# A change to a kernel

A Trainium2 kernel in Tile for eight cores. Each change is traced through the code before it is run; then its result is given, and at the end why.

## The inputs

From the reference program:

~~~python
kernel_name = 'mk_prb_d1_jaxref_r4_f7141c'
~~~

The reference program's inputs, by name, type and shape, before any split over the cores:

~~~text
L0_attn_input_tensor: bfloat16 [8, 512, 256]
L0_attn_ln_gamma: bfloat16 [256]
L0_attn_ln_beta: bfloat16 [256]
L0_attn_W_in: bfloat16 [256, 1160]
L0_attn_b_in: bfloat16 [1160]
L0_attn_A_log: bfloat16 [8]
L0_attn_D_skip: bfloat16 [8]
L0_attn_dt_bias: bfloat16 [8]
L0_attn_W_out: bfloat16 [512, 256]
L0_attn_b_out: bfloat16 [256]
L0_ffn_Wq: bfloat16 [256, 256]
L0_ffn_bq: bfloat16 [256]
L0_ffn_Wk: bfloat16 [256, 256]
L0_ffn_bk: bfloat16 [256]
L0_ffn_Wv: bfloat16 [256, 256]
L0_ffn_bv: bfloat16 [256]
L0_ffn_Wo: bfloat16 [256, 256]
L0_ffn_bo: bfloat16 [256]
L0_ffn_router_w: bfloat16 [256, 1]
L0_ffn_router_b: bfloat16 [1]
L0_ffn_W1: bfloat16 [4, 256, 1024]
L0_ffn_b1: bfloat16 [4, 1024]
L0_ffn_W2: bfloat16 [4, 1024, 256]
L0_ffn_b2: bfloat16 [4, 256]
L0_ffn_ln1_g: bfloat16 [256]
L0_ffn_ln1_b: bfloat16 [256]
L0_ffn_ln2_g: bfloat16 [256]
L0_ffn_ln2_b: bfloat16 [256]
~~~

## The kernel

This version passes the check below. Parts that the changes do not touch are left out, as marked.

~~~python
from concourse import bass, mybir
from concourse.bass import MemoryType
from concourse.libnrt import PhysicalAddress, physical_to_logical_core_id
from concourse.replica_groups import get_dma_mask_from_physical
BF = mybir.dt.bfloat16
F32 = mybir.dt.float32
F16 = mybir.dt.float16
I32 = mybir.dt.int32
ACT = mybir.ActivationFunctionType
OP = mybir.AluOpType
AX = mybir.AxisListType
EPS = 1e-5
def input_shard_spec():
    return {"L0_attn_input_tensor": (("core_a", "core_b", "hbm"), None, None)}
def bc(ap, dim, n):
    s = list(ap.shape)
    return ap.unsqueeze(dim).broadcast_to(s[:dim] + [n] + s[dim:])
def to_rank0(arm):
    rank = arm.logical % 8
    chip = arm.pa.phys - arm.pa.phys % 8
    (dst,) = [c for c in range(chip, chip + 8) if physical_to_logical_core_id(c, arm.node_id_4) == arm.logical - rank]
    pa = PhysicalAddress.from_phys(dst, node_id=arm.node_id_4)
    return rank, pa, (0xFFFF if rank == 0 else get_dma_mask_from_physical(arm.pa.phys, dst))
def kernel(tc, ins, outs):
    nc = tc.nc
    V, S, T, G = nc.vector, nc.scalar, nc.tensor, nc.gpsimd
    A = {k[8:]: v for k, v in ins.items() if k.startswith("L0_attn_")}
    F = {k[7:]: v for k, v in ins.items() if k.startswith("L0_ffn_")}
    x_in = A["input_tensor"]
    pid = nc.partition_id(engines=[mybir.EngineType.SP, mybir.EngineType.Pool])
    import contextlib
    es = contextlib.ExitStack()
# ... lines 33 to 38 stand in the diff
        def ct(shape, dt, name):
            return cst.tile(shape, dt, name=name, tag=name)
        def at(shape, dt, name):
            return pha.tile(shape, dt, name=name, tag=name)
        x_sb = ct([128, 4, 256], BF, "x_sb")
        def load_w(name, src, eng, kd, n):
            t = (at if name in ("win", "wq", "wkk", "wv", "wout") else ct)([128, kd, n], BF, name)
            eng.dma_start(out=t[:], in_=src.rearrange("(k p) n -> p k n", p=128))
            return t
        vr = ct([16, 128], BF, "vr")
        def row(r, src, n):
            nc.sync.dma_start(out=vr[r:r + n, :], in_=src.rearrange("(r c) -> r c", c=128))
        def bcast(name, src, n):
            t = ct([128, n], BF, name)
            nc.sync.dma_start(out=t[:], in_=bc(src, 0, 128))
            return t
        for tb in range(4):
            (nc.sync if tb % 2 == 0 else nc.scalar).dma_start(out=x_sb[:, tb, :], in_=x_in[0, tb * 128:(tb + 1) * 128, :])
        wq = load_w("wq", F["Wq"][:, :], nc.scalar, 2, 256)
        wkk = load_w("wkk", F["Wk"][:, :], nc.scalar, 2, 256)
        row(0, A["ln_gamma"][:], 2)
        row(2, A["ln_beta"][:], 2)
        row(6, F["bq"][:], 2)
        row(8, F["bk"][:], 2)
        row(10, F["bv"][:], 2)
        win = at([128, 2, 1160], BF, "win")
        nc.sync.dma_start(out=win[:, :, 1024:1160], in_=A["W_in"][:, 1024:1160].rearrange("(k p) n -> p k n", p=128))
        row(4, A["b_in"][1024:1152], 1)
# ... lines 67 to 86 left out
        b1l_b = bcast("b1l_b", F["ln1_b"][:], 256)
# ... lines 88 to 91 left out
        b2r = ct([128, 1024], BF, "b2r")
        V.memset(b2r[:], 0.0)
        nc.sync.dma_start(out=b2r[0:1, :], in_=F["b2"].rearrange("e n -> (e n)").unsqueeze(0))
        w1 = ct([128, 4, 2, 1024], BF, "w1")
        w2 = ct([128, 4, 8, 256], BF, "w2")
        for e in range(4):
            nc.sync.dma_start(out=w1[:, e], in_=F["W1"][e].rearrange("(k p) n -> p k n", p=128))
            nc.sync.dma_start(out=w2[:, e], in_=F["W2"][e].rearrange("(k p) n -> p k n", p=128))
        S.preload_act_table_set("natural_log_exp_and_others")
        one_bf = ct([128, 128], BF, "one_bf")
        V.memset(one_bf[:], 1.0)
        warm = ct([128, 512], BF, "warm")
        V.memset(warm[:], 1.0)
        one_h = ct([128, 128], F16, "one_h")
        V.memset(one_h[:], 1.0)
        ident = ct([128, 128], BF, "ident")
        G.affine_select(out=ident[:], in_=one_bf[:], pattern=[[-1, 128]], compare_op=OP.is_equal, fill=0.0, base=0, channel_multiplier=1)
        row0 = ct([128, 128], BF, "row0")
        G.affine_select(out=row0[:], in_=one_bf[:], pattern=[[0, 128]], compare_op=OP.is_ge, fill=0.0, base=0, channel_multiplier=-1)
        row1 = ct([128, 128], BF, "row1")
        G.affine_select(out=row1[:], in_=one_bf[:], pattern=[[0, 128]], compare_op=OP.is_ge, fill=0.0, base=1, channel_multiplier=-1)
        tri_bf = ct([128, 128], BF, "tri_bf")
        G.affine_select(out=tri_bf[:], in_=one_bf[:], pattern=[[1, 128]], compare_op=OP.is_ge, fill=0.0, base=0, channel_multiplier=-1)
        tri_h = ct([128, 128], F16, "tri_h")
        G.affine_select(out=tri_h[:], in_=one_h[:], pattern=[[1, 128]], compare_op=OP.is_ge, fill=0.0, base=0, channel_multiplier=-1)
        u_h = ct([128, 128], F16, "u_h")
        G.affine_select(out=u_h[:], in_=one_h[:], pattern=[[-1, 128]], compare_op=OP.is_gt, fill=0.0, base=0, channel_multiplier=1)
        hm = ct([128, 8], F32, "hm")
# ... lines 120 to 125 stand in the diff
            st = ct([128, n, 6], F32, name + "st")
            mv = ct([128, n, 2], F32, name + "mv")
            for i in range(n):
                V.bn_stats(out=st[:, i, :], in_=src(i))
            for i in range(n):
                V.bn_aggr(out=mv[:, i, :], in_=st[:, i, :])
            return mv
        psA = es_a.enter_context(tc.tile_pool(name="psA", bufs=3, space=MemoryType.PSUM))
        psS = es_a.enter_context(tc.tile_pool(name="psS", bufs=2, space=MemoryType.PSUM))
        psO = es_a.enter_context(tc.tile_pool(name="psO", bufs=1, space=MemoryType.PSUM))
        def pA(dt=F32, n=512):
            return psA.tile([128, n], dt, name="pA", tag="pA")
        wm = psS.tile([128, 4, 256], F32, name="sc", tag="sc")
        for i in range(14):
            T.matmul(wm[:, 0:2, :], lhsT=one_bf[:], rhs=warm[:], start=True, stop=True)
        mv = ln_stats(lambda i: x_sb[:, i, :], "x", 4)
        rs = ct([128, 8], F32, "rs")
        ve = ct([128, 8], F32, "ve")
        V.tensor_scalar(out=ve[:, 0:4], in0=mv[:, :, 1], scalar1=EPS, scalar2=None, op0=OP.add)
        V.scalar_tensor_tensor(out=ve[:, 4:8], in0=ve[:, 0:4], scalar=EPS, in1=mv[:, :, 1], op0=OP.mult, op1=OP.add)
        S.activation(out=ve[:], in_=ve[:], func=ACT.Ln)
        S.activation(out=rs[:], in_=ve[:], func=ACT.Exp, scale=-0.5)
        xn = ct([128, 4, 256], F32, "xn")
        xnb = at([128, 4, 256], BF, "xnb")
        nmb = at([128, 4, 256], BF, "nmb")
        for i in range(4):
            V.tensor_scalar(out=xnb[:, i, :], in0=x_sb[:, i, :], scalar1=mv[:, i, 0:1], scalar2=rs[:, i:i + 1], op0=OP.subtract, op1=OP.mult)
        xT = at([128, 2, 512], BF, "xT")
        uT = at([128, 2, 512], BF, "uT")
        for kd in range(2):
            pt = pA(BF, 1024)
            for tb in range(4):
                T.transpose(pt[:, tb * 128:(tb + 1) * 128], xnb[:, tb, kd * 128:(kd + 1) * 128], ident[:])
            S.copy(out=xT[:, kd, :], in_=pt[:, 0:512])
        vc = ct([128, 16], F32, "vc")
        pt = pA(BF, 1024)
        T.transpose(pt[:, 0:12], vr[0:12, :], ident[0:12, 0:12])
        V.tensor_copy(out=vc[:, 0:12], in_=pt[:, 0:12])
        b1c = ct([128, 32], F32, "b1c")
        def do_b1c():
            pt = pA(BF, 1024)
            T.transpose(pt[:, 0:32], vr2[:], ident[0:32, 0:32])
            V.tensor_copy(out=b1c[:], in_=pt[:, 0:32])
# ... lines 169 to 176 stand in the diff
            p = pA()
# ... lines 178 to 191 stand in the diff
                T.matmul(p[:, 0:256], lhsT=xT[:, kd, kb * 128:(kb + 1) * 128], rhs=wv[:, kd, :], start=(kd == 0), stop=(kd == 1))
            S.copy(out=vaug[:, kb, :, 0:16], in_=p[:, 0:256].rearrange("p (h d) -> p h d", d=16))
        do_q(0)
        do_k(0)
        wmb = psO.tile([128, 2, 8, 17], F32, name="o", tag="o")
# ... lines 197 to 204 stand in the diff
            do_v(kb)
        for kd in range(2):
            pt = pA(BF, 1024)
            for tb in range(4):
                T.transpose(pt[:, tb * 128:(tb + 1) * 128], nmb[:, tb, kd * 128:(kd + 1) * 128], ident[:])
            S.activation(out=uT[:, kd, :], in_=pt[:, 0:512], func=ACT.Identity, scale=vc[:, kd:kd + 1], bias=vc[:, 2 + kd:3 + kd])
        btm = at([128, 4, 128], BF, "btm")
        G.memset(btm[:], 0.0)
        dtp = ct([128, 4, 8], F32, "dtp")
        dbias = ct([128, 8], F32, "dbias")
        V.tensor_tensor(out=dbias[:], in0=binc_b[:, 128:136], in1=dtb_b[:], op=OP.add)
        for tb in range(4):
            p = pA()
            for kd in range(2):
                T.matmul(p[:, 0:136], lhsT=uT[:, kd, tb * 128:(tb + 1) * 128], rhs=win[:, kd, 1024:1160], start=(kd == 0), stop=(kd == 1))
            V.tensor_tensor(out=dtp[:, tb, :], in0=p[:, 128:136], in1=dbias[:], op=OP.add)
            V.tensor_tensor(out=btm[:, tb, 0:64], in0=p[:, 0:64], in1=binc_b[:, 0:64], op=OP.add)
        aneg = ct([128, 8], F32, "aneg")
        S.activation(out=aneg[:], in_=alog_b[:], func=ACT.Exp)
        dab = ct([128, 32], F32, "dab")
        dtv = ct([128, 4, 8], F32, "dtv")
        dtf = dtp[:].rearrange("p a b -> p (a b)")
        V.scalar_tensor_tensor(out=dab[:], in0=dtf, scalar=-1.0, in1=dtf, op0=OP.mult, op1=OP.min)
        S.activation(out=dab[:], in_=dab[:], func=ACT.Exp)
        S.activation(out=dab[:], in_=dab[:], func=ACT.Ln, bias=1.0)
        V.scalar_tensor_tensor(out=dtv[:].rearrange("p a b -> p (a b)"), in0=dtf, scalar=0.0, in1=dab[:], op0=OP.max, op1=OP.add)
        dta = ct([128, 4, 8], F16, "dta")
        dtt = ct([128, 4, 8], F32, "dtt")
        V.tensor_tensor(out=dtt[:], in0=dtv[:], in1=bc(aneg[:], 1, 4), op=OP.mult)
        V.tensor_scalar(out=dta[:], in0=dtt[:], scalar1=-1.0, scalar2=-60000.0, op0=OP.mult, op1=OP.max)
        pd = pA()
        dflat = dta[:].rearrange("p a b -> p (a b)")
        T.matmul(pd[:, 0:32], lhsT=tri_h[:], rhs=dflat, start=True, stop=True)
        T.matmul(pd[:, 32:64], lhsT=u_h[:], rhs=dflat, start=True, stop=True)
        T.matmul(pd[:, 64:96], lhsT=one_h[:], rhs=dflat, start=True, stop=True)
        dec = ct([128, 3, 4, 8], F32, "dec")
        S.activation(out=dec[:].rearrange("p a b c -> p (a b c)"), in_=pd[:, 0:96], func=ACT.Exp)
        attn = ct([128, 4, 256], BF, "attn")
        aT = ct([128, 2, 512], BF, "aT")
        x1 = ct([128, 4, 256], F32, "x1")
        x1T = ct([128, 2, 512], BF, "x1T")
        keys = ct([128, 4], F32, "keys")
        msk = ct([128, 4, 4], F32, "msk")
        l1 = ct([128, 4, 2], F32, "l1")
        rs1 = ct([128, 4], F32, "rs1")
        def ln1_a(tb, ps):
            pt = ps(BF, 1024)
            for kd in range(2):
                T.transpose(pt[:, kd * 128:(kd + 1) * 128], attn[:, tb, kd * 128:(kd + 1) * 128], ident[:])
            for kd in range(2):
                V.tensor_scalar(out=aT[:, kd, tb * 128:(tb + 1) * 128], in0=pt[:, kd * 128:(kd + 1) * 128], scalar1=vc[:, 10 + kd:11 + kd], scalar2=None, op0=OP.add)
            p = ps()
            T.matmul(p[:, 0:256], lhsT=row0[:], rhs=brow[:, 512:768], start=True, stop=False)
            for kd in range(2):
                T.matmul(p[:, 0:256], lhsT=aT[:, kd, tb * 128:(tb + 1) * 128], rhs=wo[:, kd, :], start=False, stop=(kd == 1))
            V.tensor_tensor(out=x1[:, tb, :], in0=p[:, 0:256], in1=xn[:, tb, :], op=OP.add)
            st = sm.tile([128, 6], F32, name="st", tag="st")
            V.bn_stats(out=st[:], in_=x1[:, tb, :])
            V.bn_aggr(out=l1[:, tb, :], in_=st[:])
        def rstd(dst, mvs, n):
            v2 = sm.tile([128, 4], F32, name="v2", tag="v2")
            V.tensor_scalar(out=v2[:, 0:n], in0=mvs, scalar1=EPS, scalar2=None, op0=OP.add)
            G.tensor_tensor(out=dst, in0=v2[:, 0:n], in1=nhalf[:, 0:n], op=OP.pow)
        def ln1_b(tb, ps, x1b_on_act):
            V.scalar_tensor_tensor(out=x1[:, tb, :], in0=x1[:, tb, :], scalar=l1[:, tb, 0:1], in1=g1_b[:], op0=OP.subtract, op1=OP.mult)
            V.scalar_tensor_tensor(out=x1[:, tb, :], in0=x1[:, tb, :], scalar=rs1[:, tb:tb + 1], in1=b1l_b[:], op0=OP.mult, op1=OP.add)
            x1b = sm.tile([128, 256], BF, name="x1b", tag="x1b")
            if x1b_on_act:
                S.copy(out=x1b[:], in_=x1[:, tb, :])
            else:
                G.tensor_copy(out=x1b[:], in_=x1[:, tb, :])
            pt = ps(BF, 1024)
            for kd in range(2):
                T.transpose(pt[:, kd * 128:(kd + 1) * 128], x1b[:, kd * 128:(kd + 1) * 128], ident[:])
            dst = x1T[:, :, tb * 128:(tb + 1) * 128]
            src = pt[:, 0:256].rearrange("p (k t) -> p k t", k=2)
            if x1b_on_act:
                S.copy(out=dst, in_=src)
            else:
                V.tensor_copy(out=dst, in_=src)
            kj = sm.tile([128, 256], F32, name="kj", tag="kj")
            V.scalar_tensor_tensor(out=kj[:], in0=x1[:, tb, :], scalar=1.0, in1=rw_b[:], op0=OP.mult, op1=OP.mult, accum_out=keys[:, tb:tb + 1])
        def router(half):
            hs = slice(half * 2, half * 2 + 2)
            kk = sm.tile([128, 2], F32, name="kk", tag="kk")
            V.tensor_scalar(out=kk[:], in0=keys[:, hs], scalar1=rb_b[:, 0:1], scalar2=None, op0=OP.add)
            ki = sm.tile([128, 2], I32, name="ki", tag="ki")
            kf = sm.tile([128, 2], F32, name="kf", tag="kf")
            gt = sm.tile([128, 2], F32, name="gt", tag="gt")
            V.tensor_copy(out=ki[:], in_=kk[:])
            V.tensor_copy(out=kf[:], in_=ki[:])
            V.tensor_tensor(out=gt[:], in0=kf[:], in1=kk[:], op=OP.is_gt)
            V.tensor_tensor(out=ki[:], in0=kf[:], in1=gt[:], op=OP.subtract)
            V.tensor_scalar(out=ki[:], in0=ki[:], scalar1=3, scalar2=None, op0=OP.bitwise_and)
            V.tensor_copy(out=kf[:], in_=ki[:])
            for e in range(4):
                V.tensor_scalar(out=msk[:, e, hs], in0=kf[:], scalar1=float(e), scalar2=None, op0=OP.is_equal)
        fill = []
        wcb = at([128, 2, 128], BF, "wcb")
        G.tensor_copy(out=wcb[:, :, 0:64], in_=win[:, :, 1088:1152])
        G.tensor_copy(out=wcb[:, :, 64:128], in_=win[:, :, 1024:1088])
        bT = at([128, 512], BF, "bT")
        cT = at([128, 512], BF, "cT")
        G.memset(bT[64:128, :], 0.0)
        def do_bc():
            p = pA()
            for kd in range(2):
                T.matmul(p[:], lhsT=win[:, kd, 1024:1152], rhs=uT[:, kd, :], start=(kd == 0), stop=(kd == 1))
            V.tensor_scalar(out=bT[0:64, :], in0=p[0:64, :], scalar1=vc[0:64, 4:5], scalar2=None, op0=OP.add)
            p = pA()
            for kd in range(2):
                T.matmul(p[:], lhsT=wcb[:, kd, :], rhs=uT[:, kd, :], start=(kd == 0), stop=(kd == 1))
            V.tensor_scalar(out=cT[:], in0=p[:], scalar1=vc[:, 5:6], scalar2=None, op0=OP.add)
        xs = at([128, 4, 512], BF, "xs")
        sz = at([128, 4, 512], BF, "sz")
        dtx = at([128, 4, 512], BF, "dtx")
        dtxe = at([128, 4, 512], BF, "dtxe")
        xd = at([128, 4, 512], BF, "xd")
# ... lines 323 to 325 left out
        def do_xs(tb):
            if tb == 0:
                V.tensor_tensor(out=ded[:], in0=dec[:, 1], in1=dtv[:], op=OP.mult)
            p = pA()
            for kd in range(2):
                T.matmul(p[:], lhsT=uT[:, kd, tb * 128:(tb + 1) * 128], rhs=win[:, kd, 512:1024], start=(kd == 0), stop=(kd == 1))
            V.tensor_tensor(out=xs[:, tb, :], in0=p[:], in1=bin_b[:], op=OP.add)
            G.tensor_tensor(out=hv(dtx[:, tb, :]), in0=hv(xs[:, tb, :]), in1=bc(dtv[:, tb, :], 2, 64), op=OP.mult)
            G.tensor_tensor(out=hv(dtxe[:, tb, :]), in0=hv(xs[:, tb, :]), in1=bc(ded[:, tb, :], 2, 64), op=OP.mult)
            G.tensor_tensor(out=hv(xd[:, tb, :]), in0=hv(xs[:, tb, :]), in1=bc(dsk_b[:], 2, 64), op=OP.mult)
        def do_z(tb):
            p = pA()
            T.matmul(p[:], lhsT=row0[:], rhs=brow[:, 0:512], start=True, stop=False)
            for kd in range(2):
                T.matmul(p[:], lhsT=uT[:, kd, tb * 128:(tb + 1) * 128], rhs=win[:, kd, 0:512], start=False, stop=(kd == 1))
            th = wk.tile([128, 512], BF, name="th", tag="th")
            S.activation(out=th[:], in_=p[:], func=ACT.Tanh, scale=0.5)
            V.scalar_tensor_tensor(out=sz[:, tb, :], in0=th[:], scalar=1.0, in1=p[:], op0=OP.add, op1=OP.mult)
        yT = at([128, 4, 512], BF, "yT")
        ss = {"bf": None, "f": None}
        drs = {}
        def do_dr(c):
            drs[c] = wk.tile([128, 8, 128], F16, name="dr", tag="dr")
            G.tensor_tensor(out=drs[c][:], in0=bc(tri_h[:], 1, 8), in1=bc(dta[:, c, :], 2, 128), op=OP.mult)
# ... lines 350 to 353 left out
        def do_gm(c):
            cs = slice(c * 128, (c + 1) * 128)
            pg = pA()
            T.matmul(pg[:, 0:128], lhsT=bT[:, cs], rhs=cT[:, cs], start=True, stop=True)
            gms[c] = wk.tile([128, 128], BF, name="gm", tag="gm")
            V.tensor_tensor(out=gms[c][:], in0=pg[:, 0:128], in1=tri_bf[:], op=OP.mult)
        def do_L(c, hh):
# ... lines 361 to 364 left out
            pl = pA()
            T.matmul(pl[:], lhsT=u_h[:], rhs=drs[c][:, hh * 4:hh * 4 + 4, :].rearrange("p a b -> p (a b)"), start=True, stop=True)
            S.activation(out=L[:, hh * 4:hh * 4 + 4, :].rearrange("p a b -> p (a b)"), in_=pl[:], func=ACT.Exp)
            V.tensor_tensor(out=M[:, hh * 4:hh * 4 + 4, :], in0=L[:, hh * 4:hh * 4 + 4, :], in1=bc(gms[c][:], 1, 4), op=OP.mult)
        def do_y(c):
            py = pA()
            for h in range(8):
                T.matmul(py[:, h * 64:(h + 1) * 64], lhsT=Ms[c][:, h, :], rhs=dtx[:, c, h * 64:(h + 1) * 64], start=True, stop=True)
            ys[c] = wk.tile([128, 512], BF, name="y", tag="y")
            V.tensor_tensor(out=ys[c][:], in0=py[:], in1=xd[:, c, :], op=OP.add)
        def do_inter(c):
            y = ys[c]
            if c > 0:
                pi = pA()
                T.matmul(pi[:], lhsT=cT[:, c * 128:(c + 1) * 128], rhs=ss["bf"][:], start=True, stop=True)
                yi = wk.tile([128, 512], BF, name="yi", tag="yi")
                V.tensor_tensor(out=hv(yi[:]), in0=hv(pi[:]), in1=bc(dec[:, 0, c, :], 2, 64), op=OP.mult)
                V.tensor_tensor(out=y[:], in0=y[:], in1=yi[:], op=OP.add)
            V.tensor_tensor(out=y[:], in0=y[:], in1=sz[:, c, :], op=OP.mult)
        def do_yT(c):
            pt = pA(BF, 1024)
            for j in range(4):
                T.transpose(pt[:, j * 128:(j + 1) * 128], ys[c][:, j * 128:(j + 1) * 128], ident[:])
            V.tensor_scalar(out=yT[:, :, c * 128:(c + 1) * 128], in0=pt[:, 0:512].rearrange("p (j t) -> p j t", j=4), scalar1=0.5, scalar2=None, op0=OP.mult)
        def do_state(c):
            ps = pA()
            T.matmul(ps[:], lhsT=btm[:, c, :], rhs=dtxe[:, c, :], start=True, stop=True)
            nf = wk.tile([128, 512], F32, name="st_f", tag="st_f")
            nb = wk.tile([128, 512], BF, name="st_bf", tag="st_bf")
            if ss["f"] is None:
                V.tensor_copy(out=nf[:], in_=ps[:])
            else:
                tmp = wk.tile([128, 512], F32, name="sttmp", tag="sttmp")
                G.tensor_tensor(out=hv(tmp[:]), in0=hv(ss["f"][:]), in1=bc(dec[:, 2, c, :], 2, 64), op=OP.mult)
                V.tensor_tensor(out=nf[:], in0=tmp[:], in1=ps[:], op=OP.add)
            G.tensor_copy(out=nb[:], in_=nf[:])
            ss["f"], ss["bf"] = nf, nb
        base = ct([128, 4, 256], F32, "base")
        xx = at([128, 4, 256], F32, "xx")
        def do_xn(i):
            G.tensor_scalar(out=xn[:, i, :], in0=x_sb[:, i, :], scalar1=mv[:, i, 0:1], scalar2=rs[:, i:i + 1], op0=OP.subtract, op1=OP.mult)
        def do_xx(i):
            G.tensor_tensor(out=xx[:, i, :], in0=x_sb[:, i, :], in1=xn[:, i, :], op=OP.add)
        def do_base(tb):
            p = pA()
            T.matmul(p[:, 0:256], lhsT=row1[:], rhs=brow[:, 768:1024], start=True, stop=False)
            for j in range(4):
                T.matmul(p[:, 0:256], lhsT=yT[:, j, tb * 128:(tb + 1) * 128], rhs=wout[:, j, :], start=False, stop=(j == 3))
            V.tensor_tensor(out=base[:, tb, :], in0=p[:, 0:256], in1=xx[:, tb, :], op=OP.add)
        f = fill.append
        f(lambda: (do_q(1), do_k(1), do_dr(0)))
        f(lambda: do_bc())
        def chunk_steps(c):
            return [
                lambda: do_xs(c),
                lambda: do_gm(c),
                lambda: (do_z(c), do_xn(c)),
                lambda: do_L(c, 0),
                lambda: (do_L(c, 1), do_dr(c + 1) if c < 3 else None),
                lambda: do_y(c),
                lambda: do_inter(c),
                lambda: (do_yT(c), do_xx(c)),
# ... lines 427 to 555 stand in the diff
            st = sm.tile([128, 6], F32, name="st", tag="st")
            V.bn_stats(out=st[:], in_=x1[:, tb, :])
            V.bn_aggr(out=l2[:, tb, :], in_=st[:])
            rstd(rs2[:, tb:tb + 1], l2[:, tb, 1:2], 1)
            V.scalar_tensor_tensor(out=x1[:, tb, :], in0=x1[:, tb, :], scalar=l2[:, tb, 0:1], in1=g2_b[:], op0=OP.subtract, op1=OP.mult)
            V.scalar_tensor_tensor(out=mine[:, tb, :], in0=x1[:, tb, :], scalar=rs2[:, tb:tb + 1], in1=base[:, tb, :], op0=OP.mult, op1=OP.add)
            for arm in tc.SwitchCoreId([mybir.EngineType.Pool]):
                rank, pa, mask = to_rank0(arm)
                cc.remote_dma(every[:, tb, rank, :], mine[:, tb, :], remote_sem=cc.sems[tb], pid=pa.pnc, routing_id=pa.rid, dma_engine_mask=mask)
# ... lines 565 to 582 stand in the diff
~~~

## The check

Each version is built for the chip and then run in the instruction-level simulator with its race detector on. The run must end, and the outputs must be finite and agree with the reference within bounds. A version can fail by a data race, a semaphore race, a deadlock, NaN or inf, wrong values, a read of memory that it has not written, or a refusal by the build. The simulator fills memory that was never written with NaN and refuses most reads of bytes that still belong to an earlier tile. Tile gives a tile its slot at its first write; tiles of one tag take their slots in the order in which the code first writes them, while other ready work may be reordered; a deadlock over slots is found when the kernel is built.

## Change 1, to the kernel above

~~~diff
--- before.py
+++ after.py
@@ -33,6 +33,7 @@
     with es:
         cst = es.enter_context(tc.tile_pool(name="cst", bufs=1))
         sm = es.enter_context(tc.tile_pool(name="sm", bufs=2))
+        hp = es.enter_context(tc.tile_pool(name="hp", bufs=2))
         es_a = contextlib.ExitStack()
         pha = es_a.enter_context(tc.tile_pool(name="pha", bufs=1))
         wk = es_a.enter_context(tc.tile_pool(name="wk", bufs=2))
@@ -120,6 +121,8 @@
         V.memset(hm[:], 1.0)
         G.affine_select(out=hm[:], in_=hm[:], pattern=[[-16, 8]], compare_op=OP.is_ge, fill=0.0, base=0, channel_multiplier=1)
         G.affine_select(out=hm[:], in_=hm[:], pattern=[[16, 8]], compare_op=OP.is_ge, fill=0.0, base=15, channel_multiplier=-1)
+        hmx = ct([128, 2], F32, "hmx")
+        V.tensor_reduce(out=hmx[:], in_=hm[:].rearrange("p (i j) -> p j i", j=2), axis=AX.X, op=OP.add)
         nhalf = ct([128, 8], F32, "nhalf")
         V.memset(nhalf[:], -0.5)
         def ln_stats(src, name, n):
@@ -169,8 +172,10 @@
         bq4 = ct([128, 2], F32, "bq4")
         V.tensor_scalar(out=bq4[:], in0=vc[:, 6:8], scalar1=0.25, scalar2=None, op0=OP.mult)
         qT = at([128, 2, 512], BF, "qT")
-        kT = at([128, 2, 512], BF, "kT")
-        kz = at([128, 16, 512], BF, "kz")
+        kz = at([128, 2, 2, 512], BF, "kz")
+        bkm = ct([128, 2, 2], F32, "bkm")
+        for j in range(2):
+            V.tensor_scalar(out=bkm[:, j, :], in0=vc[:, 8:10], scalar1=hmx[:, j:j + 1], scalar2=None, op0=OP.mult)
         vaug = at([128, 4, 16, 17], BF, "vaug")
         G.memset(vaug[:], 1.0)
         def proj_fm(w, m):
@@ -178,14 +183,13 @@
             for kd in range(2):
                 T.matmul(p[:], lhsT=w[:, kd, m * 128:(m + 1) * 128], rhs=xT[:, kd, :], start=(kd == 0), stop=(kd == 1))
             return p
-        def do_kz(h):
-            V.tensor_scalar(out=kz[:, h, :], in0=kT[:, h // 8, :], scalar1=hm[:, h % 8:h % 8 + 1], scalar2=None, op0=OP.mult)
         def do_q(m):
             p = proj_fm(wq, m)
             S.activation(out=qT[:, m, :], in_=p[:], func=ACT.Identity, bias=bq4[:, m:m + 1], scale=0.25)
         def do_k(m):
             p = proj_fm(wkk, m)
-            V.tensor_scalar(out=kT[:, m, :], in0=p[:], scalar1=vc[:, 8 + m:9 + m], scalar2=None, op0=OP.add)
+            for j in range(2):
+                V.tensor_scalar(out=kz[:, j, m, :], in0=p[:], scalar1=hmx[:, j:j + 1], scalar2=bkm[:, j, m:m + 1], op0=OP.mult, op1=OP.add)
         def do_v(kb):
             p = pA()
             for kd in range(2):
@@ -197,8 +201,6 @@
         wmf = wmb[:].rearrange("p a b c -> p (a b c)")
         for i in range(16):
             T.matmul(wmf[:, 0:256], lhsT=one_bf[:], rhs=warm[:, 0:256], start=True, stop=True)
-        for h in range(3):
-            do_kz(h)
         for i in range(4):
             V.tensor_scalar(out=nmb[:, i, :], in0=x_sb[:, i, :], scalar1=mv[:, i, 0:1], scalar2=rs[:, 4 + i:5 + i], op0=OP.subtract, op1=OP.mult)
         for kb in range(4):
@@ -427,129 +429,191 @@
             ] + ([lambda: do_state(c)] if c < 3 else []) + [lambda: do_base(c)]
         for c in range(4):
             fill += chunk_steps(c)
-        late = [
-            lambda: ln1_a(0, pA),
-            lambda: (ln1_a(1, pA), rstd(rs1[:, 0:2], l1[:, 0:2, 1], 2)),
-            lambda: ln1_b(0, pA, False),
-            lambda: ln1_b(1, pA, False),
-            lambda: (router(0), do_b1c()),
-        ]
-        pos = 30
-        for k, st in enumerate(late):
-            fill.insert(pos + 2 * k, st)
         o_sb = ct([128, 4, 16], F32, "o_rz")
-        ptp = es_a.enter_context(tc.tile_pool(name="ptp", bufs=4))
-        nfill = len(fill)
+        ptp = es_a.enter_context(tc.tile_pool(name="ptp", bufs=6))
+        lim = ct([128, 2, 2], F32, "lim")
+        bad = ct([128, 2], F32, "bad")
+        badb = ct([128, 2], BF, "badb")
+        bint = ct([1, 2], I32, "bint")
+        def check_z(half):
+            z = o_sb[:, half * 2:half * 2 + 2, :].rearrange("p a b -> p (a b)")
+            V.tensor_reduce(out=lim[:, half, 0:1], in_=z, axis=AX.X, op=OP.max)
+            V.tensor_reduce(out=lim[:, half, 1:2], in_=z, axis=AX.X, op=OP.min)
+            V.tensor_scalar(out=bad[:, half:half + 1], in0=lim[:, half, 1:2], scalar1=1e-30, scalar2=None, op0=OP.is_lt)
+            V.scalar_tensor_tensor(out=badb[:, half:half + 1], in0=lim[:, half, 0:1], scalar=1e20, in1=bad[:, half:half + 1], op0=OP.is_gt, op1=OP.add)
+        def flag(half):
+            pz = pA()
+            T.matmul(pz[0:1, 0:1], lhsT=one_bf[:, 0:1], rhs=badb[:, half:half + 1], start=True, stop=True)
+            V.tensor_copy(out=bint[:, half:half + 1], in_=pz[0:1, 0:1])
+        def do_scores(half, m, j, kp):
+            sc = [psS.tile([128, 2, 2, 256], F32, name="sc", tag="sc") for _ in range(2)]
+            for k2 in range(2):
+                kb = kp * 2 + k2
+                for i in range(4):
+                    r = slice(32 * i, 32 * i + 32)
+                    T.matmul(sc[i // 2][:, i % 2, k2, :], lhsT=kz[r, j, m, kb * 128:(kb + 1) * 128], rhs=qT[r, m, half * 256:(half + 1) * 256], start=True, stop=True)
+            pts = []
+            for a in range(2):
+                pt = ptp.tile([128, 2, 2, 256], BF, name="pt", tag="pt")
+                S.activation(out=pt[:], in_=sc[a][:], func=ACT.Exp)
+                pts.append(pt)
+            return pts
+        os_ = {}
+        def do_pv(half, m, j, pts):
+            if j == 0:
+                os_[0] = psO.tile([128, 2, 8, 17], F32, name="o", tag="o")
+            o = os_[0]
+            for i in range(4):
+                h8 = 2 * i + j
+                for q in range(2):
+                    for kb in range(4):
+                        T.matmul(o[:, q, h8, :], lhsT=pts[kb // 2][i // 2][:, i % 2, kb % 2, q * 128:(q + 1) * 128], rhs=vaug[:, kb, m * 8 + h8, :], start=(kb == 0), stop=(kb == 3))
+            if j == 1:
+                qs = slice(half * 2, half * 2 + 2)
+                rz = o_sb[:, qs, m * 8:m * 8 + 8]
+                V.reciprocal(out=rz, in_=o[:, :, :, 16])
+                if m == 1:
+                    check_z(half)
+                V.tensor_tensor(out=attn[:, qs, m * 128:(m + 1) * 128].rearrange("p q (h d) -> p q h d", d=16), in0=o[:, :, :, 0:16], in1=bc(rz, 3, 16), op=OP.mult)
+        def relu(out, p, col, on_act):
+            if on_act:
+                S.activation(out=out, in_=p, func=ACT.Relu, bias=col)
+            else:
+                V.tensor_scalar(out=out, in0=p, scalar1=col, scalar2=0.0, op0=OP.add, op1=OP.max)
+        def ffn0(e):
+            box = {}
+            def up(f2):
+                if f2 == 0:
+                    box["h"] = hp.tile([128, 8, 256], BF, name="hT", tag="hT")
+                hT = box["h"]
+                p = pA()
+                for i in range(2):
+                    f = f2 * 2 + i
+                    for kd in range(2):
+                        T.matmul(p[:, i * 256:(i + 1) * 256], lhsT=w1[:, e, kd, f * 128:(f + 1) * 128], rhs=x1T[:, kd, 0:256], start=(kd == 0), stop=(kd == 1))
+                for i in range(2):
+                    f = f2 * 2 + i
+                    relu(hT[:, f, :], p[:, i * 256:(i + 1) * 256], b1c[:, e * 8 + f:e * 8 + f + 1], i == 0 and f2 % 2 == 1)
+            def down(q):
+                hT = box["h"]
+                p = pA()
+                T.matmul(p[:, 0:256], lhsT=row0[:], rhs=b2r[:, e * 256:(e + 1) * 256], start=True, stop=False)
+                for f in range(8):
+                    T.matmul(p[:, 0:256], lhsT=hT[:, f, q * 128:(q + 1) * 128], rhs=w2[:, e, f, :], start=False, stop=(f == 7))
+                V.scalar_tensor_tensor(out=x1[:, q, :], in0=p[:, 0:256], scalar=msk[:, e, q:q + 1], in1=x1[:, q, :], op0=OP.mult, op1=OP.add)
+            return [lambda: up(0), lambda: up(1), lambda: up(2), lambda: up(3), lambda: down(0), lambda: down(1)]
+        def ln1(half, ps):
+            tbs = (half * 2, half * 2 + 1)
+            return [
+                lambda: ln1_a(tbs[0], ps),
+                lambda: (ln1_a(tbs[1], ps), rstd(rs1[:, tbs[0]:tbs[0] + 2], l1[:, tbs[0]:tbs[0] + 2, 1], 2)),
+                lambda: ln1_b(tbs[0], ps, False),
+                lambda: ln1_b(tbs[1], ps, False),
+                lambda: router(half),
+            ]
+        def guard(half):
+            return lambda: safe_softmax(half)
+        def safe_softmax(half):
+            rv = nc.values_load(bint[0:1, half:half + 1], min_val=0, max_val=256)
+            with tc.If(rv > 0, preferred_fallthrough_block=False):
+                with tc.For_i(0, 8, 1) as h8:
+                    for m in range(2):
+                        hd = h8 + m * 8
+                        of = psO.tile([128, 2, 8, 17], F32, name="o", tag="o")
+                        kh = ptp.tile([128, 1024], BF, name="pt", tag="pt")
+                        V.tensor_tensor(out=kh[:, 512:1024], in0=kz[:, 0, m, :], in1=kz[:, 1, m, :], op=OP.add)
+                        V.tensor_scalar(out=kh[:, 0:512], in0=kh[:, 512:1024], scalar1=hm[:, bass.ds(h8, 1)], scalar2=None, op0=OP.mult)
+                        for qb in range(2):
+                            q0 = half * 256 + qb * 128
+                            sc = psS.tile([128, 1024], F32, name="sc", tag="sc")
+                            T.matmul(sc[:, 0:512], lhsT=qT[:, m, q0:q0 + 128], rhs=kh[:, 0:512], start=True, stop=True)
+                            nm = ptp.tile([128, 1], F32, name="nm", tag="nm")
+                            V.tensor_reduce(out=nm[:], in_=sc[:, 0:512], axis=AX.X, op=OP.max, negate=True)
+                            pf = ptp.tile([128, 1024], BF, name="pt", tag="pt")
+                            S.activation(out=pf[:, 0:512], in_=sc[:, 0:512], func=ACT.Exp, bias=nm[:, 0:1])
+                            tp = pA(BF, 1024)
+                            for kb in range(4):
+                                T.transpose(tp[:, kb * 128:(kb + 1) * 128], pf[:, kb * 128:(kb + 1) * 128], ident[:])
+                            V.tensor_copy(out=pf[:, 512:1024], in_=tp[:, 0:512])
+                            for kb in range(4):
+                                T.matmul(of[:, 0, qb, :], lhsT=pf[:, 512 + kb * 128:512 + (kb + 1) * 128], rhs=vaug[:, kb, bass.ds(hd, 1), :].rearrange("p a b -> p (a b)"), start=(kb == 0), stop=(kb == 3))
+                        rz = ptp.tile([128, 2], F32, name="rz", tag="rz")
+                        V.reciprocal(out=rz[:], in_=of[:, 0, 0:2, 16])
+                        V.tensor_tensor(out=attn[:, half * 2:half * 2 + 2, bass.ds(hd * 16, 16)], in0=of[:, 0, 0:2, 0:16], in1=bc(rz[:], 2, 16), op=OP.mult)
+                for f in ln1(half, pA):
+                    f()
+        late = ln1(0, pA)
+        tail = fill[32:]
+        fill = fill[:32]
+        while tail or late:
+            fill += tail[:2] + late[:1]
+            tail, late = tail[2:], late[1:]
+        fill.insert(34, lambda: flag(0))
+        fill.append(lambda: do_b1c())
+        fill.append(guard(0))
+        n1 = len(fill)
+        ff = []
+        for e in range(4):
+            ff += ffn0(e)
+        fill += ff
+        upto = [4 * (s + 1) for s in range(8)]
+        for s in range(8, 16):
+            upto.append(min(32 + 6 * (s - 7), len(fill) - 10))
         done = 0
+        steps = [(half, m, j, kp) for half in range(2) for m in range(2) for j in range(2) for kp in range(2)]
         prev = None
-        def do_pv(half, h, o, pt):
-            g = h // 8
-            for q in range(2):
-                for kb in range(4):
-                    T.matmul(o[:, q, h % 8, :], lhsT=pt[:, kb, q * 128:(q + 1) * 128], rhs=vaug[:, kb, h, :], start=(kb == 0), stop=(kb == 3))
-            if h % 8 == 7:
-                qs = slice(half * 2, half * 2 + 2)
-                V.reciprocal(out=o_sb[:, qs, g * 8:g * 8 + 8], in_=o[:, :, :, 16])
-                if half == 1 and g == 1:
-                    check_z()
-                V.tensor_tensor(out=attn[:, qs, g * 128:(g + 1) * 128].rearrange("p q (h d) -> p q h d", d=16), in0=o[:, :, :, 0:16], in1=bc(o_sb[:, qs, g * 8:g * 8 + 8], 3, 16), op=OP.mult)
-        lim = ct([128, 2], F32, "lim")
-        bad = ct([128, 1], F32, "bad")
-        badb = ct([128, 1], BF, "badb")
-        def check_z():
-            z = o_sb[:].rearrange("p a b -> p (a b)")
-            V.tensor_reduce(out=lim[:, 0:1], in_=z, axis=AX.X, op=OP.max)
-            V.tensor_reduce(out=lim[:, 1:2], in_=z, axis=AX.X, op=OP.min)
-            V.tensor_scalar(out=bad[:], in0=lim[:, 1:2], scalar1=1e-30, scalar2=None, op0=OP.is_lt)
-            V.scalar_tensor_tensor(out=badb[:], in0=lim[:, 0:1], scalar=1e20, in1=bad[:], op0=OP.is_gt, op1=OP.add)
-        for half in range(2):
-            for h in range(16):
-                if h % 8 == 0:
-                    o = psO.tile([128, 2, 8, 17], F32, name="o", tag="o")
-                if half == 0 and h + 3 < 16:
-                    do_kz(h + 3)
-                sc = psS.tile([128, 4, 256], F32, name="sc", tag="sc")
-                for kb in range(4):
-                    T.matmul(sc[:, kb, :], lhsT=kz[:, h, kb * 128:(kb + 1) * 128], rhs=qT[:, h // 8, half * 256:(half + 1) * 256], start=True, stop=True)
-                pt = ptp.tile([128, 4, 256], BF, name="pt", tag="pt")
-                S.activation(out=pt[:], in_=sc[:], func=ACT.Exp)
-                ci = half * 16 + h
-                do_pv(half, h, o, pt)
-                want = min(nfill, ((ci + 1) * nfill + 30) // 31)
-                if half == 0:
-                    want = min(want, 28)
-                while done < want:
-                    fill[done]()
-                    done += 1
-        while done < nfill:
-            fill[done]()
-            done += 1
-        pz = pA()
-        T.matmul(pz[0:1, 0:1], lhsT=one_bf[:, 0:1], rhs=badb[:], start=True, stop=True)
-        bint = ct([1, 1], I32, "bint")
-        V.tensor_copy(out=bint[:], in_=pz[0:1, 0:1])
-        rv = nc.values_load(bint[0:1, 0:1], min_val=0, max_val=256)
-        with tc.If(rv > 0, preferred_fallthrough_block=False):
-            with tc.For_i(0, 8, 1) as h8:
-                for m in range(2):
-                    hd = h8 + m * 8
-                    of = psO.tile([128, 2, 8, 17], F32, name="o", tag="o")
-                    for qb in range(4):
-                        sc = psS.tile([128, 4, 256], F32, name="sc", tag="sc")
-                        sf = sc[:].rearrange("p a b -> p (a b)")
-                        T.matmul(sf[:, 0:512], lhsT=qT[:, m, qb * 128:(qb + 1) * 128], rhs=kz[:, bass.ds(hd, 1), :].rearrange("p a b -> p (a b)"), start=True, stop=True)
-                        nm = ptp.tile([128, 1], F32, name="nm", tag="nm")
-                        V.tensor_reduce(out=nm[:], in_=sf[:, 0:512], axis=AX.X, op=OP.max, negate=True)
-                        pt = ptp.tile([128, 4, 256], BF, name="pt", tag="pt")
-                        pf = pt[:].rearrange("p a b -> p (a b)")
-                        S.activation(out=pf[:, 0:512], in_=sf[:, 0:512], func=ACT.Exp, bias=nm[:, 0:1])
-                        tp = pA(BF, 1024)
-                        for kb in range(4):
-                            T.transpose(tp[:, kb * 128:(kb + 1) * 128], pf[:, kb * 128:(kb + 1) * 128], ident[:])
-                        V.tensor_copy(out=pf[:, 512:1024], in_=tp[:, 0:512])
-                        for kb in range(4):
-                            T.matmul(of[:, 0, qb, :], lhsT=pf[:, 512 + kb * 128:512 + (kb + 1) * 128], rhs=vaug[:, kb, bass.ds(hd, 1), :].rearrange("p a b -> p (a b)"), start=(kb == 0), stop=(kb == 3))
-                    rz = ptp.tile([128, 4], F32, name="rz", tag="rz")
-                    V.reciprocal(out=rz[:], in_=of[:, 0, 0:4, 16])
-                    V.tensor_tensor(out=attn[:, :, bass.ds(hd * 16, 16)], in0=of[:, 0, 0:4, 0:16], in1=bc(rz[:], 2, 16), op=OP.mult)
-            for tb in range(2):
-                ln1_a(tb, pA)
-            rstd(rs1[:, 0:2], l1[:, 0:2, 1], 2)
-            for tb in range(2):
-                ln1_b(tb, pA, False)
-            router(0)
+        cur = []
+        for s, (half, m, j, kp) in enumerate(steps):
+            cur.append(do_scores(half, m, j, kp))
+            if prev is not None:
+                do_pv(*prev)
+                prev = None
+            if kp == 1:
+                prev = (half, m, j, cur)
+                cur = []
+            while done < upto[s]:
+                fill[done]()
+                done += 1
+        do_pv(*prev)
+        late = ln1(1, pA)
+        late.insert(2, lambda: flag(1))
+        rest = fill[done:]
+        while rest or late:
+            for f in rest[:1] + late[:1]:
+                f()
+            rest, late = rest[1:], late[1:]
+        safe_softmax(1)
         es_a.close()
         psB = es.enter_context(tc.tile_pool(name="psB", bufs=4, space=MemoryType.PSUM))
         psW = es.enter_context(tc.tile_pool(name="psW", bufs=3, space=MemoryType.PSUM))
-        hp = es.enter_context(tc.tile_pool(name="hp", bufs=2))
         def pB(dt=F32, n=512):
             return psB.tile([128, n], dt, name="pB", tag="pB")
         mine = ct([128, 4, 256], BF, "mine")
         l2 = ct([128, 4, 2], F32, "l2")
         rs2 = ct([128, 4], F32, "rs2")
-        def ffn(half, e):
-            hs = slice(half * 256, half * 256 + 256)
-            hT = hp.tile([128, 8, 256], BF, name="hT", tag="hT")
-            for f2 in range(4):
-                p = pB()
-                for i in range(2):
-                    f = f2 * 2 + i
-                    for kd in range(2):
-                        T.matmul(p[:, i * 256:(i + 1) * 256], lhsT=w1[:, e, kd, f * 128:(f + 1) * 128], rhs=x1T[:, kd, hs], start=(kd == 0), stop=(kd == 1))
-                for i in range(2):
-                    f = f2 * 2 + i
-                    col = b1c[:, e * 8 + f:e * 8 + f + 1]
-                    if i == 0 or (half == 0 and e == 0):
-                        S.activation(out=hT[:, f, :], in_=p[:, i * 256:(i + 1) * 256], func=ACT.Relu, bias=col)
-                    else:
-                        V.tensor_scalar(out=hT[:, f, :], in0=p[:, i * 256:(i + 1) * 256], scalar1=col, scalar2=0.0, op0=OP.add, op1=OP.max)
-            for q in range(2):
-                tb = half * 2 + q
+        def ffn1(tb, e):
+            ts = slice(tb * 128, tb * 128 + 128)
+            box = []
+            def up():
+                hT = hp.tile([128, 8, 256], BF, name="hT", tag="hT")
+                box.append(hT)
+                for f4 in range(2):
+                    p = pB()
+                    for i in range(4):
+                        f = f4 * 4 + i
+                        for kd in range(2):
+                            T.matmul(p[:, i * 128:(i + 1) * 128], lhsT=w1[:, e, kd, f * 128:(f + 1) * 128], rhs=x1T[:, kd, ts], start=(kd == 0), stop=(kd == 1))
+                    for i in range(4):
+                        f = f4 * 4 + i
+                        relu(hT[:, f, 0:128], p[:, i * 128:(i + 1) * 128], b1c[:, e * 8 + f:e * 8 + f + 1], f % 2 == 0)
+            def down():
+                hT = box[0]
                 p = psW.tile([128, 256], F32, name="pW", tag="pW")
                 T.matmul(p[:], lhsT=row0[:], rhs=b2r[:, e * 256:(e + 1) * 256], start=True, stop=False)
                 for f in range(8):
-                    T.matmul(p[:], lhsT=hT[:, f, q * 128:(q + 1) * 128], rhs=w2[:, e, f, :], start=False, stop=(f == 7))
+                    T.matmul(p[:], lhsT=hT[:, f, 0:128], rhs=w2[:, e, f, :], start=False, stop=(f == 7))
                 V.scalar_tensor_tensor(out=x1[:, tb, :], in0=p[:], scalar=msk[:, e, tb:tb + 1], in1=x1[:, tb, :], op0=OP.mult, op1=OP.add)
+            return up, down
         every = ct([128, 4, 8, 256], BF, "every")
         cc = es.enter_context(tc.collective(replica_groups=[list(range(8))], shared_outs=[every[:]], sems=4))
         def ln2(tb):
@@ -565,18 +629,15 @@
             with tc.If(pid == 0):
                 cc.wait_inc(cc.sems[tb], 96, acquire=[every[:, tb]])
                 nc.sync.dma_start(out=outs[0][:, tb * 128:(tb + 1) * 128, :].rearrange("r p d -> p r d"), in_=every[:, tb])
-        for tb in (2, 3):
-            ln1_a(tb, pB)
-        rstd(rs1[:, 2:4], l1[:, 2:4, 1], 2)
-        ffn(0, 0)
-        for tb in (2, 3):
-            ln1_b(tb, pB, True)
-        router(1)
-        for e in range(1, 4):
-            ffn(0, e)
-        ln2(0)
-        ln2(1)
-        for e in range(4):
-            ffn(1, e)
-        ln2(2)
+        units = [(tb, *ffn1(tb, e)) for tb in (2, 3) for e in range(4)]
+        units[0][1]()
+        for n, (tb, up, down) in enumerate(units):
+            if n + 1 < len(units):
+                units[n + 1][1]()
+            down()
+            if n == 0:
+                ln2(0)
+                ln2(1)
+            if n == 3:
+                ln2(2)
         ln2(3)
~~~

### Trace

1. The diff, in order.
   - Pool `hp` (bufs=2) opens early, before phase A.
   - `hmx` [128,2] is reduced from `hm`.
   - `kT` and the 16-head `kz` give way to `kz` [128,2,2,512] plus `bkm`.
   - `do_kz` goes, and `do_k` writes `kz` itself.
   - The three early `do_kz` calls go.
   - The fill list is rebuilt. `ptp` goes from 4 to 6 slots. `check_z`, `flag` and `bint` become per half.
   - Scores use 32-row matmuls into two `sc` tiles. PV works on pairs of steps, and its `o` tile lives across two calls.
   - `safe_softmax(half)` (If, For_i, tags `o`, `sc`, `pt`, `pA`) is put into the fill for half 0. `ffn0` joins the fill.
   - The tail uses `ffn1` units and a new `ln2` order.

2. Masks. `hm[p,h]` is 1 for 16h <= p < 16h+16. With `"p (i j) -> p j i"`, column j of `hmx` sums heads 2i+j, so it is 1 on the even or odd 16-row groups. `do_k` gives `p*hmx + bk*hmx`, with `bkm` taken from `vc[:, 8:10]`, written just above. Rows 32i..32i+31 of `kz[:, j, m]` therefore keep head 2i+j only, which matches `h8 = 2 * i + j`.

3. Could the 32-row matmuls collide in PSUM? Both operands start at 32i, one of the row-tile starts that the Trainium skill's tensor engine page lists. That skill's PSUM page warns that different row tiles must not write one bank at the same time. An `sc` tile is 2*2*256*4 = 4096 B, which is two banks. `sc[i // 2][:, i % 2, k2, :]` puts i=0..3 in four separate banks, and k2 only picks the half of a bank belonging to the same row tile. Row tiles stay apart within a step. On reuse a slot waits for its Exp reader.

4. PSUM total: psA 3 banks, psS 2*2 = 4, psO 1 (2*8*17*4 = 1088 B). That is 8 of 8. SBUF: `kz` falls from 16384 to 4096 B and `kT` frees 2048 B. Early `hp` adds 2*4096 and `ptp` adds 2*2048. This is a decrease of about 2 KiB, before small tiles.

5. `pt` slots. Each step writes 2 tiles. Steps 0 and 1 hold 4, and step 2 takes the last 2 before `do_pv(*prev)` frees the first 4. Step 3 then has room. Six slots are enough for the main loop alone.

6. Length of the fill. Two lambdas come first, then chunks of 8 + state + base = 10, 10, 10, and 9 for c=3: 41 in all. `fill[:32]` leaves 9 in `tail`, with 5 in `late`. Rounds of 2+1 four times, then 1+1, add 14, giving 46. `flag(0)` at index 34 gives 47. `do_b1c` is index 47 and `guard(0)` index 48. Then `ffn0` adds 24, total 73.

7. `upto`: 4, 8, ..., 32 for s=0..7. Then min(32+6(s-7), 63) gives s=8: 38, s=9: 44, s=10: 50, s=11: 56, s=12: 62, s=13 to 15: 63. `flag(0)` runs in step 8. `check_z(0)` was written in the same step by `do_pv(0,1,1)`, before the fill loop, so `badb` is there. `ln1_a(0)` at index 35 also follows that PV, so `attn` for half 0 is complete. Index 48 falls in step 10, whose loop takes 44 to 50.

8. State at step 10. The step index decodes to half=1, m=0, j=1, kp=0. Step 9 was (1,0,0,1), so it set `prev = (1,0,0,cur)`. Step 10 writes its scores, then calls `do_pv(1,0,0)`. Since j is 0, that runs `os_[0] = psO.tile(... tag="o")`, and its matmuls write the tile. The reads of the tile (`V.reciprocal(out=rz, in_=o[:, :, :, 16])` and the attn product) stand under `if j == 1`. That call is `do_pv(1,0,1)`, made in step 12, because its `prev` is set at step 11.

9. Then the fill loop of step 10 calls `safe_softmax(0)`. Inside its If it makes `of = psO.tile([128, 2, 8, 17], F32, name="o", tag="o")` and writes it by `T.matmul(of[:, 0, qb, :], ...)`. `psO` is `bufs=1`, so that write needs the slot that the half-1 `o` holds. Question: can that `o` be released first?

10. Its release depends on all its accessors, among them the PV matmuls and reads of `do_pv(1,0,1)`. Could the scheduler move these ahead of the If? They read the probabilities of steps 10 and 11. Step 11's come from `do_scores(1,0,1,1)`, whose `sc` and `pt` tiles are written in code after the guard. The guard also writes tiles tagged `sc` and `pt` (`sc`, `kh`, `pf`). Tiles of one tag are first written in code order, so step 11's `sc` and `pt` must follow the guard's. The If is moreover one unit that nothing outside may interleave with.

11. The cycle is closed: `of` waits for the release of `o`; that release waits for `do_pv(1,0,1)`; that needs step 11's `pt`; and step 11's `pt` waits behind the guard's tiles, inside the If where `of` is waiting. It does not depend on whether the branch is taken at run time, since slots are settled when the kernel is built.

12. Would a step of slack avoid it? At s=8 or s=12 a `do_pv` with j=1 has just closed its `o`, and nothing would be held. The bound 50 at s=10, against index 48, puts the guard between the j=0 and j=1 calls.

13. The `pt` pool at the guard: the two tiles of step 10 are live and four slots remain. `kh` and one `pf` fit. No second cycle arises there.

14. `safe_softmax(1)` after the loop: `do_pv(*prev)` has run j=1, so `o` is free there. The fallback sums both `kz` halves to recover the full key and masks by `hm`, which is sound.

15. `ffn1`: `units[0][1]()` writes hT, then each next `up` comes before the current `down`. At most two hT are live against `hp` bufs=2. `ffn0` keeps one at a time. `x1T` for half 0 is written by `ln1_b` before `ffn0`, and `b1c` by index 47.

16. Ranking: the only failure found is the slot cycle over `psO`, certain on every schedule and met while building. The forecast is a deadlock, found when the kernel is built.

Verdict before the run: it deadlocks (chance of passing: 4 in 100).

### Result

The version deadlocked.

~~~text
concourse.bass_interp.DeadlockException: Deadlock detected!
Tile pt_1122 (needed by I-1108, BassTileConditionalBlock from kernel.py::518) is waiting for a slot of tag 'pt' (without tag= or offset=, a tile's tag is its name) of pool 'ptp' (bufs=6); only 2 of that tag's slots are held (by pt_1022, pt_1024), but this control-flow block can't start until as many are free as its body uses.
If the tiles on a line above must be live at the same time, raise bufs= for their tag or give some of them another tag.
Core 0, ins I-1265, InstMatmult from kernel.py::493 deadlocked waiting for instruction I-1245, InstTensorCopy from kernel.py::286 to complete in instruction I-1265
Core 0, ins I-1265, InstMatmult from kernel.py::493 deadlocked waiting for instruction I-1235, InstTensorCopy from kernel.py::286 to complete in instruction I-1265
Core 0, ins I-1265, InstMatmult from kernel.py::493 deadlocked waiting for instruction I-1243, InstMatmult from kernel.py::280 to start in instruction I-1265
Core 0, ins I-1266, InstMatmult from kernel.py::493 deadlocked waiting for instruction I-1265, InstMatmult from kernel.py::493 to start in instruction I-1266
Core 0, ins I-1266, InstMatmult from kernel.py::493 deadlocked waiting for instruction I-1243, InstMatmult from kernel.py::280 to start in instruction I-1266
Core 0, ins I-1267, InstMatmult from kernel.py::493 deadlocked waiting for instruction I-124
~~~

## Trying a fix

The message names `pt_1122` in the body of the If: tag `pt` has six slots and two, `pt_1022` and `pt_1024`, are held. For each `m` the body takes one `kh` and two `pf`, six `pt` tiles in all, so four free slots cannot start it. `upto` 50 against index 48 puts `fill.append(guard(0))` in step 10, whose two probability tiles wait for `do_pv(1,0,1)`, and that needs step 11's, written behind the block. The half-1 `o` is held likewise. The printed list is cut. A repair can give the block both tags free. Every fill position follows a `do_scores`, so moving the index alone fails. Before step 12's scores, an early `do_pv(*prev)` closes `o` and all `pt` tiles. `ffn0` must stay behind the guard.

~~~diff
--- before.py
+++ after.py
@@ -551,5 +551,4 @@
         fill.insert(34, lambda: flag(0))
         fill.append(lambda: do_b1c())
-        fill.append(guard(0))
         n1 = len(fill)
         ff = []
@@ -559,5 +558,5 @@
         upto = [4 * (s + 1) for s in range(8)]
         for s in range(8, 16):
-            upto.append(min(32 + 6 * (s - 7), len(fill) - 10))
+            upto.append(min(32 + 6 * (s - 7), n1 if s < 12 else len(fill) - 10))
         done = 0
         steps = [(half, m, j, kp) for half in range(2) for m in range(2) for j in range(2) for kp in range(2)]
@@ -565,4 +564,8 @@
         cur = []
         for s, (half, m, j, kp) in enumerate(steps):
+            if s == 12:
+                do_pv(*prev)
+                prev = None
+                guard(0)()
             cur.append(do_scores(half, m, j, kp))
             if prev is not None:
~~~

After step 11 exactly 48 fill entries are done, so `do_b1c` precedes the guard and `ffn0` follows it. The early `do_pv(1,0,1)` reads the last live `pt` tiles and closes `o`; `sc` and `pA` tiles have all their readers before the block. The second guard already stands after the last `do_pv`. No memory is added. The remaining risk is a fault that the build stop hid, in the row-tiled scores or the new tail. Chance of passing: 77 in 100.

The patched version passed the check.

The run confirms that the pipelined version builds and passes once the first guard stands where no `pt` tile and no `o` is held; it was not run on a chip. The patch cures the fault. The `pt` and `o` slots were freed together, so the passing run does not separate them; the message of the failed build reports `pt`. "so moving the index alone fails" is too broad: entries left in `rest` run after the last `do_pv`, though behind `ffn0`. It gives up step 12's scores before `do_pv(1,0,1)` and the `ffn0` entries in steps 10 and 11.

## Why change 1 failed

The deciding rule is in the message: a control-flow block starts only when as many slots of a tag are free as its body uses. The order of first writes within a tag, from the check's own text, keeps the later tiles behind the block. Before the change the If also wrote `pt` tiles, but it stood after every `do_pv`, so no slot of the tag was still held when it came.

On a chip. The build stops while the instructions are being ordered, so no program exists and nothing reaches a chip.

The trace in hindsight. The forecast of a deadlock was right. Steps 8 to 11 reached it through the `o` slot of `psO`, while the message names `pt`. Step 10 does place step 11's `pt` behind the guard.

Step 13 is false: "`kh` and one `pf` fit. No second cycle arises there." The body writes 2 * (1 + 2) = 6 `pt` tiles and four slots are free.

Step 12 is false: "nothing would be held" at s=8 or s=12. The pair of that step is in `cur`, so two `pt` slots are held. The patched version does place the guard in step 12, but ahead of that step's scores.

The `o` cycle follows from the code, but the printed part of the message does not report it and no run tested it alone. The patched version removes it together with the `pt` cycle.

To carry over. When a conditional block is moved into a loop that keeps tiles live across steps, count for every pool tag all tiles its body is the first to write, over unrolled passes, and compare that with the slots free at that point. For a tag of which its body uses only tiles that it is the first to write, the block needs that many free before it starts, up to the tag's `bufs`: the kernel before the change wrote eight `pt` tiles in its If with `bufs=4` and passed, because no `pt` slot was still held there.
